# A change to a kernel

A Trainium2 kernel in raw Bass. Each change is traced through the code before it is run; then its result is given, and at the end why.

## The inputs

From the reference program:

~~~python
kernel_name = 'mk_adj_ffn_d1_adj_r2_adc160'
_drawn_inputs = setup_inputs
def setup_inputs(seed: int=0):
    np.random.seed(seed)
    _w = jnp.asarray
    def _rec_inputs():
        import jax
        import jax.numpy as jnp
        _gk = jax.random.key(seed)
        x = -0.0005207 + 1.001 * jax.random.normal(jax.random.fold_in(_gk, 1), (2048, 256), jnp.float32)
        _a = jax.random.bernoulli(jax.random.fold_in(_gk, 2), 0.00390625, (2048, 2048))
        adj = _a.astype(jnp.int32)
        return (x, adj)
    x, adj = _rec_inputs()
    def _L0_gnn_setup():
        import jax, jax.numpy as jnp
        import numpy as np
        HEAD_SIZE = 8
        QK_DIM = 256
        V_DIM = 256
        N = 2048
        ATT_DIM = QK_DIM // HEAD_SIZE
        SCALE = ATT_DIM ** (-0.5)
        NEG_FILL = jnp.float32(-9000000000000000.0)
        key = jax.random.key(seed)
        k1, k2, k3, k4 = jax.random.split(key, 4)
        x1 = jax.random.normal(k1, (N, QK_DIM), dtype=jnp.float32)
        x2 = jax.random.normal(k2, (N, QK_DIM), dtype=jnp.float32)
        v = jax.random.normal(k3, (N, V_DIM), dtype=jnp.float32)
        adj = jax.random.randint(k4, (N, N), 0, 2, dtype=jnp.int32)
        return {'x1': x1, 'x2': x2, 'v': v, 'adj': adj}
    _L0_gnn_all = _L0_gnn_setup()
    _L0_gnn_in = {k: v for k, v in _L0_gnn_all.items() if k in ('x2', 'v')}
    del _L0_gnn_all
    def _L0_ffn_setup():
        import jax, jax.numpy as jnp
        import numpy as np
        TOP_K = 2
        key = jax.random.key(seed)
        ks = jax.random.split(key, 7)
        B, S, D = (4, 2048, 256)
        E, H = (16, 4 * 256)
        s_in = 1.0 / np.sqrt(D)
        s_h = 1.0 / np.sqrt(H)
        return {'x': jax.random.normal(ks[0], (B, S, D), dtype=jnp.float32), 'Wg': jax.random.normal(ks[1], (D, E), dtype=jnp.float32) * s_in, 'bg': jnp.zeros((E,), dtype=jnp.float32), 'W1': jax.random.normal(ks[2], (E, D, H), dtype=jnp.float32) * s_in, 'b1': jnp.zeros((E, H), dtype=jnp.float32), 'W2': jax.random.normal(ks[3], (E, H, D), dtype=jnp.float32) * s_h, 'b2': jnp.zeros((E, D), dtype=jnp.float32)}
    _L0_ffn_all = _L0_ffn_setup()
    _L0_ffn_in = {k: v for k, v in _L0_ffn_all.items() if k in ('Wg', 'bg', 'W1', 'b1', 'W2', 'b2')}
    del _L0_ffn_all
    return {'x': x, 'adj': adj, 'L0_gnn_x2': _L0_gnn_in['x2'], 'L0_gnn_v': _L0_gnn_in['v'], 'L0_ffn_Wg': _L0_ffn_in['Wg'], 'L0_ffn_bg': _L0_ffn_in['bg'], 'L0_ffn_W1': _L0_ffn_in['W1'], 'L0_ffn_b1': _L0_ffn_in['b1'], 'L0_ffn_W2': _L0_ffn_in['W2'], 'L0_ffn_b2': _L0_ffn_in['b2']}
def setup_inputs(seed=0):
    import zlib
    import numpy as np
    out = dict(_drawn_inputs(seed))
    spreads = {'L0_ffn_bg': (0.0, 0.1), 'L0_ffn_b1': (0.0, 0.1), 'L0_ffn_b2': (0.0, 0.1)}
    factors = {}
    for name, (base, spread) in spreads.items():
        noise = np.random.default_rng([zlib.crc32(name.encode()), seed]).standard_normal(out[name].shape)
        drawn = base * np.exp(spread * noise) if base else spread * noise
        out[name] = jnp.asarray(drawn.astype(out[name].dtype))
    for name, factor in factors.items():
        out[name] = (out[name] * factor).astype(out[name].dtype)
    return out
~~~

## The kernel

This version passes the check below. Parts that the changes do not touch are left out, as marked.

~~~python
import math
from collections import namedtuple
from contextlib import ExitStack
import concourse.bass as bass
from concourse import mybir
F32, F32R, BF16, I32, U32 = mybir.dt.float32, mybir.dt.float32r, mybir.dt.bfloat16, mybir.dt.int32, mybir.dt.uint32
ALU = mybir.AluOpType
ACT = mybir.ActivationFunctionType
AX = mybir.AxisListType
Shared = namedtuple("Shared", "place banks ident ones ahead scattered t_done s_done pv_done x1_out")
KEYS_AT, SCORES_AT, PROBS_AT, VALUES_AT, ARENA = 0, 65536, 98304, 163840, 180224
Programs = namedtuple("Programs", "sync gpsimd scalar vector tensor")
def attention_stage(nc, ctx, shared, experts, x, adj, x2, v, wg, bg, x1, slots_x, first_rows, region):
    ident, ones, ahead, scattered = shared.ident, shared.ones, shared.ahead, shared.scattered
    t_done, s_done, pv_done, x1_out = shared.t_done, shared.s_done, shared.pv_done, shared.x1_out
    E = wg.shape[1]
    TOPK = 2
    N, D = x.shape
    H = 8
    DH = D // H
    P = 128
    NT = N // P
    KS = 3 * DH
    HALF = N // 2
    BANK = 512
    GRP = N // BANK
    BPG = BANK // P
    BATCH = 4
    SM = 4
    SCALE = DH ** -0.5
    MASKED = 9000000000000000.0
    EPS = 1e-5
    x_t = x.rearrange("(t p) d -> t p d", p=P)
# ... lines 34 to 39 left out
    DC = D // P
    REGION = region
    WIDTH = slots_x.shape[1]
    ID, WT = D, D + 1
    def sb(name, shape, dt):
        return ctx.enter_context(nc.sbuf_tensor(name, shape, dt))
    def sem(name):
        return ctx.enter_context(nc.semaphore(name))
    keysT = shared.place("keysT", [KS, H, N], F32R, KEYS_AT)
    scores = shared.place("scores", [P, SM, N], F32, SCORES_AT)
    probsT = shared.place("probsT", [P, H, NT, P], F32, PROBS_AT)
# ... lines 51 to 57 stand in the diff
    x_res = sb("x_res", [P, D], F32)
    att = sb("att", [P, D], F32)
# ... lines 60 to 65 left out
    nscale = sb("nscale", [P, NT], F32)
    stats = x1_sb[:, 0:6 * NT].rearrange("p (t c) -> p t c", c=6)
    veps, rstd, newton = (x1_sb[:, (6 + i) * NT:(7 + i) * NT] for i in range(3))
    wg_sb = sb("wg_sb", [P, DC, E], F32)
    bg_bc = sb("bg_bc", [P, E], F32)
    before = sb("before", [P, P], BF16)
    iota_e = sb("iota_e", [P, E], F32)
    y_mid = sb("y_mid", [P, D], F32)
    y_row = sb("y_row", [P, TOPK, WIDTH], F32)
    pad_id = sb("pad_id", [P, 1], F32)
    row_id = sb("row_id", [P, 1], F32)
# ... lines 77 to 83 stand in the diff
    y_veps, y_rstd, y_newton = (y_small[:, i:i + 1] for i in range(3))
    y_bits = sb("y_bits", [P, 1], I32)
# ... lines 86 to 88 left out
    top_at = sb("top_at", [P, TOPK], F32)
    pos = xn[:, TOPK * E:TOPK * E + E]
    at12 = xn[:, 0:TOPK * E].rearrange("p (k e) -> p k e", e=E)
# ... lines 92 to 97 left out
    x2_all = scores[:, 0:2, :].rearrange("p a n -> p (a n)").rearrange("p (t d) -> p t d", d=D)
    k_nat = [scores[:, 2 + i // 2, i % 2 * HALF:i % 2 * HALF + H * KS].rearrange("p (h c d) -> p h c d", c=3, d=DH)
             .bitcast(F32R) for i in range(4)]
    s_ps, t_ps, (o_ps, a_ps) = shared.banks[0:2], shared.banks[2:4], shared.banks[4:6]
    x_in, v_in, pads_ready, padded = sem("x_in"), sem("v_in"), sem("pads_ready"), sem("padded")
    pad_step, ids_ready = sem("pad_step"), sem("ids_ready")
    x2_in = [sem(f"x2_in{i}") for i in range(4)]
    ident_zero, ident_ready = sem("ident_zero"), sem("ident_ready")
    k_hi, k_split, k_tr, k_dve, k_act = sem("k_hi"), sem("k_split"), sem("k_tr"), sem("k_dve"), sem("k_act")
    ln_step, ln_ready = sem("ln_step"), sem("ln_ready")
# ... lines 108 to 114 stand in the diff
    den_ready, att_ready, x1_ready = sem("den_ready"), sem("att_ready"), sem("x1_ready")
    wg_in, stats_step, stats_ready = sem("wg_in"), sem("stats_step"), sem("stats_ready")
    route_step, pool_waited, row_normed = sem("route_step"), sem("pool_waited"), sem("row_normed")
    yT_done, yT_ev, lg_done, lg_ready = sem("yT_done"), sem("yT_ev"), sem("lg_done"), sem("lg_ready")
    picked, ranked, ranks_ready, slots_found = sem("picked"), sem("ranked"), sem("ranks_ready"), sem("slots_found")
    lg_step, centred = sem("lg_step"), sem("centred")
    diff_ready, ediff_ready, wt_step, wt_ready = sem("diff_ready"), sem("ediff_ready"), sem("wt_step"), sem("wt_ready")
# ... lines 122 to 127 stand in the diff
    WT_SUM, POS, AHEAD, WT_FIRST, CHOSEN, WT_SECOND, SLOTS = 21, 22, 23, 24, 26, 27, 28
    def routed(r, what):
        return SLOTS * (r - FAST) + what
    last_small = sb("last_small", [P, 2, 4], F32)
    last_of = sb("last_of", [P, 2, TOPK], U32)
    last_pos = sb("last_pos", [P, E], F32)
    last_chosen = sb("last_chosen", [P, TOPK, E], F32)
# ... lines 135 to 141 stand in the diff
    def copied(groups, it, h, g=GRP - 1):
        return (it * H + h) * len(groups) + sum(1 for i in groups if i <= g)
    FIRST, MID, LAST, DRAIN = range(4)
    def back(phase, it, h, d):
        if phase == FIRST and h < d or phase == DRAIN and h >= d:
            return None
        return (it, h - d) if h >= d else (it - 1, h - d + H)
    def wait(eng, s, value):
        if not isinstance(value, int) or value > 0:
            eng.wait_ge(s, value)
    def tiles(step):
        step(FIRST, 0, 0)
        for it in range(1, NT - 1):
            step(MID, it, it % 2)
        step(LAST, NT - 1, 1)
    def to_route(it):
        return None if isinstance(it, int) and it < 2 else it - 2
# ... lines 159 to 169 left out
    def sync(sp):
        sp.dma_start(x2_all[:, 0:4, :], x2_p[:, 0:4, :]).then_inc(x2_in[0], 16)
        sp.dma_start(x_q[:, :], x_t[0]).then_inc(xq_in, 16)
        for i in range(1, 4):
            sp.dma_start(x2_all[:, 4 * i:4 * i + 4, :], x2_p[:, 4 * i:4 * i + 4, :]).then_inc(x2_in[i], 16)
# ... lines 175 to 177 left out
        experts.load_biases(sp)
        sp.dma_start(bg_bc[:, :], bg.rearrange("(a e) -> a e", a=1).to_broadcast([P, E])).then_inc(wg_in, 16)
        def pad_regions():
            sp.wait_ge(pads_ready, 1)
            for e in range(E):
                row = e * REGION
                whole = first_rows // P * P
                sp.dma_start(slots_x[row:row + whole, :].rearrange("(c p) w -> p c w", p=P),
# ... lines 186 to 192 stand in the diff
                wait(sp, x1_ready, it - 1)
# ... lines 194 to 199 stand in the diff
        sp.dma_start(x_res[:, :], x_t[NT - 1]).then_inc(xr_in, 16)
        sp.wait_ge(t_done, GRP * (H * NT - 2))
        sp.wait_ge(s_done, 2 * H * NT)
        experts.load_weights(sp, 0)
        sp.wait_ge(t_done, GRP * H * NT)
        experts.load_weights(sp, 1)
        sp.wait_ge(x1_ready, NT)
        sp.dma_start(x1_t[NT - 1], x1_sb[:, :]).then_inc(x1_out, 16)
    def gpsimd(pool):
        pool.dma_start(masks[0][:, :], adj_t[0]).then_inc(adj_in, 16)
        nc.gpsimd.memset(ident[:, :], 0.0).then_inc(ident_zero, 1)
# ... lines 211 to 213 left out
        pool.wait_ge(ident_zero, 1)
        nc.gpsimd.affine_select(out=ident[:, :], in_=ident[:, :], compare_op=ALU.not_equal, fill=1.0, base=0,
# ... lines 216 to 246 stand in the diff
        nc.gpsimd.memset(y_row[:, :, WT + 1:WIDTH], 0.0)
        nc.gpsimd.iota(row_id[:, :], pattern=[[0, 1]], base=0, channel_multiplier=1, allow_small_or_imprecise_dtypes=True)
# ... lines 249 to 257 left out
        def chain(r, first):
            n = [2 + first]
            def do(ins):
# ... lines 261 to 263 left out
                pool.sem_inc(pool_waited, 1)
# ... lines 265 to 290 left out
        def scatter(r):
            do = chain(r, NORM + PICK)
            pool.wait_ge(ranks_ready, r + 1)
            pool.sem_inc(pool_waited, 1)
# ... lines 295 to 300 left out
            pool.sem_inc(slots_found, 1)
# ... lines 302 to 304 left out
            pool.sem_inc(pool_waited, 1)
            for k in range(TOPK):
                pool.indirect_dma_start(out=slots_x[:, :], out_offset=bass.IndirectOffsetOnAxis(ap=slot_of[:, k:k + 1], axis=0),
                                        in_=y_row[:, k, :], in_offset=None).then_inc(scattered, 16)
        def tile(phase, it, odd):
            r = to_route(it)
# ... lines 311 to 320 stand in the diff
                wait(pool, x1_out, 16 * (it - 1))
# ... lines 322 to 327 stand in the diff
            pool.wait_ge(last_step, routed(r, RSTD))
            if i == 0:
                pool.wait_ge(scattered, 16 * TOPK * r)
            else:
                pool.wait_ge(pads_zero, 1)
            pool.sem_inc(pool_waited, 1)
            row_at = row_id if i == 0 else last_row_id
            nc.gpsimd.tensor_copy(rows[:, :, ID:ID + 1].bitcast(I32), row_at[:, :].unsqueeze(1).to_broadcast([P, TOPK, 1])
                                  ).then_inc(ids_ready, 1)
            tt(rows[:, 0, 0:D], last_mid[i][:, :], rstd_at.to_broadcast([P, D]), ALU.mult)
            tt(rows[:, 1, 0:D], last_mid[i][:, :], rstd_at.to_broadcast([P, D]), ALU.mult).then_inc(row_normed, 1)
        def last_scatter(r):
            i = r - FAST
# ... lines 341 to 343 left out
            pool.sem_inc(pool_waited, 1)
            for k in range(TOPK):
# ... lines 346 to 352 stand in the diff
        last_rows_of(NT - 2)
        last_scatter(NT - 2)
        experts.clear_rows(pool)
        last_rows_of(NT - 1)
        last_scatter(NT - 1)
# ... lines 358 to 374 stand in the diff
            act.wait_ge(x2_in[q], 16)
            for t in keys_of(q):
                key_high(t)
                if t - 2 in ACT_KEYS:
# ... lines 379 to 391 stand in the diff
                if two is not None and not (phase == FIRST and h == 2):
                    copy_group(*two, 0)
                    copy_group(*two, 1)
                prev = back(phase, it, h, 1)
                if prev is not None:
# ... lines 397 to 399 left out
                    nc.scalar.activation(buf, buf, ACT.Exp, bias=row_min[:, 1, g % 4:g % 4 + 1], scale=-1.0,
                                         accum_out=row_sum[:, bass.ds(t * H + g, 1)]).then_inc(exp_done, 1)
                if phase == FIRST and h == 1:
                    copy_group(it, 0, 0)
                    copy_group(it, 0, 1)
                if h == 6 and to_route(it) is not None:
                    weigh(to_route(it))
# ... lines 407 to 419 stand in the diff
            wait(act, t_done, GRP * (H * t + g) + grp + 1)
            if not (isinstance(t, int) and t == 0):
                act.wait_ge(pv_done, 2 * t - 1 + g // BATCH)
            nc.scalar.copy(probsT[:, g, BPG * grp:BPG * grp + BPG, :],
# ... lines 424 to 448 left out
    def vector(dve):
# ... lines 450 to 464 left out
        def inverse_root(at, step):
            var, root, new = veps[:, at], rstd[:, at], newton[:, at]
            if step == 0:
                ln(nc.vector.tensor_scalar(var, mean_var[:, at, 1], EPS, None, ALU.add))
                ln(nc.vector.tensor_scalar(new.bitcast(I32), var.bitcast(I32), 1, None, ALU.logical_shift_right))
                ln(nc.vector.tensor_scalar(root.bitcast(I32), new.bitcast(I32), -1.0, float(0x5f3759df), ALU.mult, ALU.add))
                return
            ln(nc.vector.tensor_tensor(new, root, root, ALU.mult))
            ln(nc.vector.tensor_tensor(new, new, var, ALU.mult))
            ln(nc.vector.tensor_scalar(new, new, -0.5, 1.5, ALU.mult, ALU.add))
            ln(nc.vector.tensor_tensor(root, root, new, ALU.mult))
            if step == 3:
                nc.vector.tensor_scalar(nscale[:, at], root, -SCALE, None, ALU.mult).then_inc(ln_ready, 1)
# ... lines 478 to 480 left out
        for step in range(2):
            inverse_root(slice(0, 1), step)
        counted = 1
        for t in range(NT):
# ... lines 485 to 491 left out
            if t in LN_AT:
                if counted == 1:
                    dve.wait_ge(x_in, 16)
                for i in range(counted, counted + LN_STEP):
# ... lines 496 to 501 stand in the diff
        def find_stats(r, step):
            if step == 0:
# ... lines 504 to 506 left out
            dve.wait_ge(stats_step, 4 * r + step if step < 3 else 4 * r + step - 1)
            if step == 1:
                wait(dve, row_normed, r)
                dve.sem_inc(dve_waited, 1)
                nc.vector.bn_aggr(out=y_mv[:, :], in_=y_stats[:, :]).then_inc(stats_step, 1)
            elif step == 2:
                wait(dve, yT_done, r)
                dve.sem_inc(dve_waited, 1)
                nc.vector.tensor_scalar(y_mid[:, :], x1_sb[:, :], y_mv[:, 0:1], None, ALU.subtract).then_inc(centred, 1)
                nc.vector.tensor_scalar(y_veps, y_mv[:, 1:2], EPS, None, ALU.add).then_inc(stats_step, 1)
            elif step == 4:
                dve.sem_inc(dve_waited, 1)
# ... lines 519 to 573 left out
        def tile(phase, it, odd):
            for h in range(H):
                u = H * it + h
                if phase != DRAIN:
# ... lines 578 to 581 left out
                    dve.sem_inc(dve_waited, 1)
# ... lines 583 to 586 left out
                if phase != DRAIN:
                    dve.wait_ge(s_done, 2 * u + 2)
                    dve.wait_ge(mask_done, 2 * it + 2)
                    dve.wait_ge(first_min, u + 1)
                    dve.sem_inc(dve_waited, 1)
                    dve.sem_inc(dve_waited, 1)
# ... lines 593 to 596 left out
                if phase == FIRST and h == 1:
                    for i in range(1, NT):
# ... lines 599 to 607 stand in the diff
                    slot_free(dve, t, g)
                    if phase == FIRST and g == H - 1 or phase == MID and isinstance(it, int) and it == 1 and g == H - 1:
                        dve.wait_ge(padded, 16 * 2 * E)
                    copy_group(t, g, 2)
                if phase != FIRST and h == 7:
                    dve.wait_ge(exp_done, H * it)
                    wait(dve, att_ready, it - 1)
                    nc.vector.reciprocal(r_den[:, :], row_sum[:, bass.ds((it - 1) * H, H)]).then_inc(den_ready, 1)
# ... lines 616 to 618 left out
                    nc.vector.tensor_tensor(att[:, :].rearrange("p (h d) -> p h d", d=DH),
                                            a_ps[:, 0:D].rearrange("p (h d) -> p h d", d=DH),
                                            r_den[:, :].unsqueeze(2).to_broadcast([P, H, DH]), ALU.mult).then_inc(att_ready, 1)
# ... lines 622 to 626 left out
                if phase != FIRST and h in (1, 5):
# ... lines 628 to 630 left out
                    nc.vector.tensor_copy(out=outT[:, h // BATCH, :], in_=o_ps[:, 0:P]).then_inc(outT_ev, 1)
        def after(r, what):
            dve.wait_ge(last_step, routed(r, what))
            dve.sem_inc(dve_waited, 1)
        def last_stats(r):
            i = r - FAST
            var = last_small[:, i, 0:1]
# ... lines 638 to 641 left out
            if i == 0:
# ... lines 643 to 649 stand in the diff
        def last_root(r):
            i = r - FAST
            var, root, new, half = (last_small[:, i, c:c + 1] for c in range(4))
            after(r, VEPS)
            nc.vector.tensor_scalar(y_bits[:, :], var.bitcast(I32), 1, None, ALU.logical_shift_right).then_inc(last_step, 1)
            nc.vector.tensor_scalar(half, var, -0.5, None, ALU.mult).then_inc(last_step, 1)
# ... lines 656 to 670 left out
        def last_picks(r):
# ... lines 672 to 674 left out
            nc.vector.scalar_tensor_tensor(out=lg[:, :], in0=a_ps[:, DC * P:DC * P + E], scalar=last_small[:, i, 1:2], in1=bg_bc[:, :],
                                           op0=ALU.mult, op1=ALU.add).then_inc(last_step, 1)
# ... lines 677 to 680 left out
            nc.vector.tensor_tensor(diff[:, :], top8[:, 1:2], top8[:, 0:1], ALU.subtract).then_inc(last_step, 1)
            after(r, AT)
            nc.vector.tensor_copy(top_at[:, :], top8_at[:, 0:TOPK]).then_inc(last_step, 1)
            dve.wait_ge(slots_found, FAST)
            after(r, AT_FP)
            for k in range(TOPK):
                nc.vector.tensor_scalar(pick[:, k, :], iota_e[:, :], top_at[:, k:k + 1], None, ALU.is_equal).then_inc(last_step, 1)
# ... lines 688 to 705 stand in the diff
            for k in range(TOPK):
                nc.vector.tensor_tensor_reduce(out=last_chosen[:, k, :], in0=pick[:, k, :], in1=last_pos[:, :], scale=1.0, scalar=0.0,
                                               op0=ALU.mult, op1=ALU.add, accum_out=last_fp[:, k:k + 1]).then_inc(last_step, 1)
            after(r, WT_FIRST)
            nc.vector.tensor_tensor(rows[:, 1, WT:WT + 1], ediff[:, :], rows[:, 0, WT:WT + 1], ALU.mult).then_inc(last_step, 1)
# ... lines 711 to 716 left out
        def copy_out(half):
            dve.wait_ge(pv_done, 2 * NT - 1 + half)
            dve.wait_ge(o_tr, NT - 1)
            nc.vector.tensor_copy(out=outT[:, half, :], in_=o_ps[:, 0:P]).then_inc(outT_ev, 1)
# ... lines 721 to 728 left out
        dve.wait_ge(exp_done, H * NT)
# ... lines 730 to 735 stand in the diff
        nc.vector.tensor_tensor(att[:, :].rearrange("p (h d) -> p h d", d=DH), a_ps[:, 0:D].rearrange("p (h d) -> p h d", d=DH),
                                r_den[:, :].unsqueeze(2).to_broadcast([P, H, DH]), ALU.mult).then_inc(att_ready, 1)
        dve.wait_ge(att_ready, NT)
# ... lines 739 to 741 left out
        last_stats(NT - 1)
# ... lines 743 to 772 stand in the diff
                    keys_copied(pe, NT - 1)
            else:
                wait(pe, row_ready, u)
            for c in range(HALF // BANK):
                m = half * HALF + c * BANK
                last = nc.tensor.matmul(s_ps[half][:, c * BANK:c * BANK + BANK], queriesT[:, h, :], keysT[:, h, m:m + BANK],
                                        start=True, stop=True)
            last.then_inc(s_done, 1)
# ... lines 781 to 794 left out
        def value_products(t, half, quarter, last=False):
# ... lines 796 to 814 left out
        def transpose_rows(r, queries):
            pe.wait_ge(centred, r + 1)
            pe.wait_ge(q_ev, queries)
            pe.wait_ge(att_ready, r + 1)
            if isinstance(r, int) and r > FAST:
                pe.wait_ge(last_step, routed(r - 1, AHEAD))
            else:
                wait(pe, ranks_ready, r)
            mid = last_mid[max(r - FAST, 0)] if isinstance(r, int) else y_mid
            for k in range(DC):
                last = nc.tensor.transpose(a_ps[:, k * P:k * P + P], mid[:, k * P:k * P + P], ident[:, :])
            last.then_inc(yT_done, 1)
# ... lines 827 to 834 left out
        def rank(r):
            if isinstance(r, int) and r >= FAST:
                pe.wait_ge(last_step, routed(r, PICKS))
            else:
                pe.wait_ge(picked, r + 1)
                pe.wait_ge(lg_step, 3 * r + 1)
            nc.tensor.matmul(a_ps[:, DC * P:DC * P + E], before[:, :], picks[:, :], start=True, stop=True)
# ... lines 842 to 848 stand in the diff
                last = nc.tensor.transpose(a_ps[:, half * P:half * P + P], outT[:, half, :], ident[:, :])
            last.then_inc(o_tr, 1)
        pe.wait_ge(ident_ready, 1)
        for q in range(4):
            for t in keys_of(q):
# ... lines 854 to 856 left out
                for h in range(H):
                    last = nc.tensor.transpose(s_ps[t % 2][0:KS, h * P:h * P + P],
# ... lines 859 to 865 stand in the diff
            for h in range(H):
                ahead = phase in (FIRST, MID) or phase == LAST and h < H - 1
                nxt = (it, h + 1) if h < H - 1 else (it + 1, 0)
                prev = back(phase, it, h, 2)
                if prev is not None and not (phase == FIRST and h == 2):
# ... lines 871 to 875 left out
                products = phase == DRAIN and h < 6 or phase == MID or phase == LAST or phase == FIRST and h >= 6
                t, half = (it, 0) if h >= 6 else (it - 1, 0 if h < 2 else 1)
                if products:
                    value_products(t, half, (h - 6) % 4)
                if prev is not None:
# ... lines 881 to 895 stand in the diff
        tiles(tile)
        last = NT - 1
# ... lines 898 to 904 stand in the diff
        transpose_probs(last, H - 1, 0)
        transpose_probs(last, H - 1, 1)
# ... lines 907 to 918 stand in the diff
FirstSteps = namedtuple("FirstSteps", "load_biases load_weights split_up_high split_up_low order_consts clear_rows")
def expert_stage(nc, ctx, shared, x1, w1, b1, w2, b2, slots_x, block_rows, region):
    ahead, scattered, ident2 = shared.ahead, shared.scattered, shared.ident
    pv_done, x1_out = shared.pv_done, shared.x1_out
    N, D = x1.shape
    E, _, HID = w1.shape
    P = 128
    NT = N // P
    TOPK = 2
    B = block_rows
    DC = D // P
    HC = HID // P
    BANK = 512
    WIDTH = slots_x.shape[1]
# ... lines 933 to 936 left out
    SORTED = E - FIXED
# ... lines 938 to 942 left out
    PIECES = 2
# ... lines 944 to 958 left out
    def sb(name, shape, dt):
        return ctx.enter_context(nc.sbuf_tensor(name, shape, dt))
    def sem(name):
        return ctx.enter_context(nc.semaphore(f"expert_{name}"))
    def carve(at, *tensors):
        parts = []
        for name, rows, shape, dt in tensors:
# ... lines 966 to 1003 left out
    turn = sb("turn", [1, SORTED], F32)
# ... lines 1005 to 1013 left out
    step, table_ready, pool_waited = sem("step"), sem("table_ready"), sem("pool_waited2")
# ... lines 1015 to 1022 left out
    def wait(eng, s, value):
        if not isinstance(value, int) or value > 0:
            eng.wait_ge(s, value)
# ... lines 1026 to 1084 left out
    def split_up_low(dve, k):
        up_low(dve, 0, 0, k)
# ... lines 1087 to 1183 left out
    def scalar(act):
# ... lines 1185 to 1208 left out
        def add_weighted(s, i, written):
            parts = pieces(s if isinstance(s, int) else E)
            for q, (_, rows) in enumerate(parts):
                act.wait_ge(yb_done, written + len(parts))
                act.wait_ge(meta_done, s + 1)
                half = q // 2 * D
# ... lines 1215 to 1219 left out
        for piece in range(PIECES):
# ... lines 1221 to 1224 left out
        experts = {}
# ... lines 1226 to 1244 left out
        for q, (_, rows) in enumerate(pieces(E - 1)):
# ... lines 1246 to 1261 left out
    def vector(dve):
# ... lines 1263 to 1319 left out
        def down_low(s, i, piece):
            n = W2C // PIECES
            cols = slice(W1C + piece * n, W1C + piece * n + n)
            dve.wait_ge(w2_hi, PIECES * s + piece + 1)
            tt(w_lo[:, i, cols], w_raw[:, i, cols], w_hi[:, i, cols].bitcast(F32), ALU.subtract).then_inc(w2_lo, 1)
        def x_low(s, i):
            n = columns(s)
            for k in range(DC):
                dve.wait_ge(x_hi, DC * s + k + 1)
                tt(xT_lo[:, i, k, 0:n], xt_ps[k][:, 0:n], xT_hi[:, i, k, 0:n].bitcast(F32), ALU.subtract).then_inc(x_lo, 1)
        def split_hidden(s, i, c):
# ... lines 1331 to 1335 left out
            tt(hT_lo[:, i, c, 0:n], hid[:, c % 2, 0:n], hT_hi[:, i, c, 0:n].bitcast(F32), ALU.subtract).then_inc(h_lo, 1)
        order_experts()
        dve.wait_ge(b_tr, 1)
        nc.vector.tensor_copy(out=b1T[:, :], in_=yT_ps[0][:, 0:E * HC])
# ... lines 1340 to 1348 stand in the diff
                if c in (1, 2) and s > 0:
                    down_low(s, s % 2, c - 1)
# ... lines 1351 to 1383 left out
    def tensor(pe):
# ... lines 1385 to 1388 left out
        def transpose_rows(s, i, loaded):
            pe.wait_ge(sx_in[i], loaded)
            wait(pe, x_lo, DC * s)
            for k in range(DC):
                for q, (at, _) in enumerate(pieces(s if isinstance(s, int) else E)):
                    last = nc.tensor.transpose(xt_ps[k][:, at:at + P], x_in[:, i, q, k * P:k * P + P], ident2[:, :])
                last.then_inc(xt_done, 1)
        def up(s, i, c):
# ... lines 1397 to 1401 left out
            for t, (w, x, k) in enumerate(terms):
                at = k * HID + c * P
# ... lines 1404 to 1406 left out
        def down(s, i, c):
# ... lines 1408 to 1414 left out
            for k in range(DC):
                for t, (w, x) in enumerate(((w_hi, hT_hi), (w_hi, hT_lo), (w_lo, hT_hi))):
                    at = W1C + c * D + k * P
# ... lines 1418 to 1458 left out
def layer(nc, x, adj, x2, v, wg, bg, w1, b1, w2, b2, out):
    P = 128
    N, D = x.shape
    E = w1.shape[0]
    rows = 5 * P // 2
    region = N + rows
    slots_x = nc.dram_tensor("slots_x", [E * region, D + 4], F32).ap()
    ctx = ExitStack()
    with ctx:
        def sb(name, shape, dt):
            return ctx.enter_context(nc.sbuf_tensor(name, shape, dt))
        def sem(name):
            return ctx.enter_context(nc.semaphore(name))
# ... lines 1472 to 1476 left out
        shared = Shared(place, banks, sb("ident", [P, P], F32), sb("ones", [P, P], BF16),
                        sb("ahead", [P, E], F32), sem("scattered"), sem("t_done"), sem("s_done"), sem("pv_done"), sem("x1_out"))
        first, experts = expert_stage(nc, ctx, shared, out, w1, b1, w2, b2, slots_x, rows, region)
# ... lines 1480 to 1516 left out
~~~

## The check

Each version is built for the chip and then run in the instruction-level simulator with its race detector on. The run must end, and the outputs must be finite and agree with the reference within bounds. A version can fail by a data race, a semaphore race, a deadlock, NaN or inf, wrong values, a read of memory that it has not written, or a refusal by the build. The simulator fills memory that was never written with NaN and refuses most reads of bytes that still belong to an earlier tile.

## Change 1, to the kernel above

~~~diff
--- before.py
+++ after.py
@@ -51,7 +51,9 @@
     values = shared.place("values", [P, NT, D], F32, VALUES_AT)
     masks = [sb(f"mask{i}", [P, N], BF16) for i in range(2)]
     queriesT = sb("queriesT", [KS, H, P], F32R)
-    q_nat = sb("q_nat", [P, H, 3, DH], F32R)
+    q_both = sb("q_both", [P, 2 * BANK], F32R)
+    q_nat = q_both[:, 0:BANK].rearrange("p (i s c d) -> p i s c d", s=2, c=2, d=DH)
+    q_held = q_both[:, BANK:2 * BANK]
     x_q = sb("x_q", [P, D], F32)
     x_mid = sb("x_mid", [P, D], F32)
     xn = sb("xn", [P, D], F32)
@@ -77,7 +79,7 @@
     ediff = sb("ediff", [P, 1], F32)
     wt_sum = sb("wt_sum", [P, 1], F32)
     diff = sb("diff", [P, 1], F32)
-    yT = sb("yT", [P, DC * P], F32)
+    yT = q_both[:, 2 * BANK - DC * P:2 * BANK].bitcast(F32)
     y_stats = sb("y_stats", [P, 6], F32)
     y_mv = sb("y_mv", [P, 2], F32)
     y_small = sb("y_small", [P, 8], F32)
@@ -108,7 +110,8 @@
     adj_in, xq_in, xr_in = sem("adj_in"), sem("xq_in"), sem("xr_in")
     mask_done, dve_waited = sem("mask_done"), sem("dve_waited")
     xn_done, hi_done, q_split = sem("xn_done"), sem("hi_done"), sem("q_split")
-    q_tr, q_ev = sem("q_tr"), sem("q_ev")
+    q_tr, q_ev, q_dup = sem("q_tr"), sem("q_ev"), sem("q_dup")
+    q_in = [sem(f"q_in{i}") for i in range(2)]
     first_min, row_ready, exp_done = sem("first_min"), sem("row_ready"), sem("exp_done")
     dve_ev, act_ev = sem("dve_ev"), sem("act_ev")
     outT_ev, o_tr = sem("outT_ev"), sem("o_tr")
@@ -122,6 +125,7 @@
     consts_ready = sem("consts_ready")
     last_step, last_id, pads_zero = sem("last_step"), sem("last_id"), sem("pads_zero")
     root_done = sem("root_done")
+    seeded, root_step = sem("seeded"), sem("root_step")
     FAST = NT - 2
     STATS, AGGR, VEPS, BITS, HALVED, SEED = range(1, 7)
     RSTD, LOGITS, TOP, AT, DIFF, AT_FP, PICK, PICKS = 12, 13, 14, 15, 16, 17, 19, 20
@@ -135,7 +139,7 @@
     last_fp = sb("last_fp", [P, TOPK], F32)
     last_row_id = sb("last_row_id", [P, 1], F32)
     last_mid = (y_mid, x_mid)
-    last_rows = (y_row, q_nat[:, :, :, :].rearrange("p h c d -> p (h c d)")[:, 0:TOPK * WIDTH].bitcast(F32)
+    last_rows = (y_row, q_both[:, 0:TOPK * WIDTH].bitcast(F32)
                  .rearrange("p (k w) -> p k w", w=WIDTH))
     DVE_GROUPS = (2,)
     ACT_GROUPS = (0, 1, 3)
@@ -186,7 +190,7 @@
                              pad_row.unsqueeze(1).to_broadcast([P, whole // P, WIDTH])).then_inc(padded, 16)
                 sp.dma_start(slots_x[row + whole:row + first_rows, :], pad_row[0:first_rows - whole, :]).then_inc(padded, 16)
         def tile(phase, it, odd):
-            if phase in (FIRST, MID):
+            if phase == MID:
                 wait(sp, xn_done, it + 1)
                 sp.dma_start(x_q[:, :], x_t[it + 1]).then_inc(xq_in, 16)
             if phase != FIRST:
@@ -194,6 +198,8 @@
                 sp.dma_start(x_res[:, :], x_t[it - 1]).then_inc(xr_in, 16)
                 wait(sp, x1_ready, it)
                 sp.dma_start(x1_t[it - 1], x1_sb[:, :]).then_inc(x1_out, 16)
+        sp.wait_ge(xn_done, 1)
+        sp.dma_start(x_q[:, :], x_t[1]).then_inc(xq_in, 16)
         pad_regions()
         tiles(tile)
         sp.wait_ge(x1_ready, NT - 1)
@@ -216,31 +222,46 @@
                                 pattern=[[-1, P]], channel_multiplier=1).then_inc(ident_ready, 1)
         pool.wait_ge(pad_step, 1)
         nc.gpsimd.tensor_copy(pad_row[:, ID:ID + 1].bitcast(I32), pad_id[:, :]).then_inc(pads_ready, 1)
+        def other_roots():
+            at = slice(1, NT)
+            var, root, new = veps[:, at], rstd[:, at], newton[:, at]
+            pool.wait_ge(seeded, 1)
+            for turn in range(3):
+                nc.gpsimd.tensor_tensor(new, root, root, ALU.mult).then_inc(root_step, 1)
+                pool.wait_ge(root_step, 4 * turn + 1)
+                nc.gpsimd.tensor_tensor(new, new, var, ALU.mult).then_inc(root_step, 1)
+                pool.wait_ge(root_step, 4 * turn + 2)
+                nc.gpsimd.tensor_scalar(new, new, -0.5, 1.5, ALU.mult, ALU.add).then_inc(root_step, 1)
+                pool.wait_ge(root_step, 4 * turn + 3)
+                nc.gpsimd.tensor_tensor(root, root, new, ALU.mult).then_inc(root_step, 1)
+                pool.wait_ge(root_step, 4 * turn + 4)
+            nc.gpsimd.tensor_scalar(nscale[:, at], root, -SCALE, None, ALU.mult).then_inc(ln_ready, 1)
         def split_queries(t):
             wait(pool, xq_in, 16 * t + 16)
             if isinstance(t, int) and t < 2:
                 pool.wait_ge(ln_ready, t + 1)
-            wait(pool, q_split, t)
+            wait(pool, q_split, 2 * t)
             row = [P, D]
             nc.gpsimd.tensor_tensor(out=x_mid[:, :], in0=x_q[:, :], in1=mean_var[:, bass.ds(t, 1), 0].to_broadcast(row),
                                     op=ALU.subtract).then_inc(xn_done, 1)
             wait(pool, xn_done, t + 1)
-            wait(pool, q_tr, 2 * t)
+            wait(pool, q_tr, t)
             scale = nscale[:, bass.ds(t, 1)].to_broadcast(row)
             nc.gpsimd.tensor_tensor(out=xn[:, :], in0=x_mid[:, :], in1=scale, op=ALU.mult)
-            for c in range(2):
-                nc.gpsimd.tensor_tensor(out=q_nat[:, :, c, :], in0=x_mid[:, :].rearrange("p (h d) -> p h d", d=DH),
-                                        in1=nscale[:, bass.ds(t, 1)].unsqueeze(2).to_broadcast([P, H, DH]),
+            for s in range(2):
+                nc.gpsimd.tensor_tensor(out=q_nat[:, :, s, 0, :], in0=x_mid[:, s * P:s * P + P].rearrange("p (i d) -> p i d", d=DH),
+                                        in1=nscale[:, bass.ds(t, 1)].unsqueeze(2).to_broadcast([P, BATCH, DH]),
                                         op=ALU.mult).then_inc(hi_done, 1)
             wait(pool, hi_done, 2 * t + 2)
-            nc.gpsimd.tensor_tensor(out=q_nat[:, :, 2, :], in0=xn[:, :].rearrange("p (h d) -> p h d", d=DH),
-                                    in1=q_nat[:, :, 0, :].bitcast(F32), op=ALU.subtract).then_inc(q_split, 1)
+            for s in range(2):
+                nc.gpsimd.tensor_tensor(out=q_nat[:, :, s, 1, :], in0=xn[:, s * P:s * P + P].rearrange("p (i d) -> p i d", d=DH),
+                                        in1=q_nat[:, :, s, 0, :].bitcast(F32), op=ALU.subtract).then_inc(q_split, 1)
         for q in range(4):
             if q == 2:
                 split_queries(0)
             for t in keys_of(q):
                 pool.wait_ge(k_hi, 2 * t + 2)
-                nc.gpsimd.tensor_tensor(out=k_nat[t % 4][:, :, 1, :], in0=x2_all[:, t, :].rearrange("p (h d) -> p h d", d=DH),
+                nc.gpsimd.tensor_tensor(out=k_nat[t % 4][:, :, 2, :], in0=x2_all[:, t, :].rearrange("p (h d) -> p h d", d=DH),
                                         in1=k_nat[t % 4][:, :, 0, :].bitcast(F32), op=ALU.subtract).then_inc(k_split, 1)
         nc.gpsimd.memset(ones[:, :], 1.0)
         nc.gpsimd.memset(before[:, :], 1.0).then_inc(route_step, 1)
@@ -311,10 +332,14 @@
             if phase in (FIRST, MID):
                 wait(pool, row_ready, H * it)
                 pool.dma_start(masks[1 - odd][:, :], adj_t[it + 1]).then_inc(adj_in, 16)
+                if phase == FIRST:
+                    other_roots()
                 split_queries(it + 1)
             if r is not None:
                 normalise(r)
                 pick_experts(r)
+            if phase in (FIRST, MID):
+                place_queries(it + 1)
             if phase != FIRST:
                 wait(pool, xr_in, 16 * it)
                 wait(pool, att_ready, it)
@@ -322,6 +347,15 @@
                 nc.gpsimd.tensor_tensor(out=x1_sb[:, :], in0=att[:, :], in1=x_res[:, :], op=ALU.add).then_inc(x1_ready, 1)
             if r is not None:
                 scatter(r)
+        def place_queries(t):
+            pool.wait_ge(q_ev, 3 + t)
+            for half in range(2):
+                if half:
+                    pool.wait_ge(s_done, 2 * H * t)
+                at, heads = 2 * DH * half, slice(BATCH * half, BATCH * half + BATCH)
+                held = q_held.rearrange("p (h n) -> p h n", n=P)
+                pool.dma_start(queriesT[0:2 * DH, heads, :], held[at:at + 2 * DH, :, :]).then_inc(q_in[half], 16)
+                pool.dma_start(queriesT[2 * DH:KS, heads, :], held[at:at + DH, :, :]).then_inc(q_in[half], 16)
         def last_rows_of(r):
             i = r - FAST
             rows, rstd_at = last_rows[i], last_small[:, i, 1:2]
@@ -346,7 +380,8 @@
                 pool.indirect_dma_start(out=slots_x[:, :], out_offset=bass.IndirectOffsetOnAxis(ap=last_of[:, i, k:k + 1], axis=0),
                                         in_=last_rows[i][:, k, :], in_offset=None).then_inc(scattered, 16)
         tiles(tile)
-        pool.wait_ge(q_tr, 2 * NT)
+        pool.wait_ge(q_tr, NT)
+        pool.wait_ge(q_in[1], 32 * (NT - 1))
         nc.gpsimd.memset(last_rows[1][:, :, WT + 1:WIDTH], 0.0).then_inc(pads_zero, 1)
         ts(last_row_id[:, :], row_id[:, :], float(P), None, ALU.add).then_inc(last_id, 1)
         pool.wait_ge(last_id, 1)
@@ -358,17 +393,23 @@
     def scalar(act):
         def key_high(t):
             wait(act, k_tr, t - 3)
-            for c in (0, 2):
+            for c in (0, 1):
                 nc.scalar.copy(k_nat[t % 4][:, :, c, :], x2_all[:, t, :].rearrange("p (h d) -> p h d", d=DH)).then_inc(k_hi, 1)
         def copy_keys(t):
             act.wait_ge(k_tr, t + 1)
             nc.scalar.copy(keysT[:, :, t * P:t * P + P], s_ps[t % 2][0:KS, :].rearrange("p (h n) -> p h n", n=P)
                            ).then_inc(k_act, 1)
-        def copy_queries(t, half):
-            wait(act, q_tr, 2 * t + half + 1)
-            wait(act, s_done, 2 * (H * (t - 1) + BATCH * half + BATCH))
-            nc.scalar.copy(queriesT[:, BATCH * half:BATCH * half + BATCH, :],
-                           a_ps[0:KS, :].rearrange("p (h n) -> p h n", n=P)).then_inc(q_ev, 1)
+        def first_queries(half):
+            act.wait_ge(q_tr, 1)
+            at = 2 * DH * half
+            nc.scalar.copy(queriesT[0:2 * DH, BATCH * half:BATCH * half + BATCH, :],
+                           a_ps[at:at + 2 * DH, :].rearrange("p (h n) -> p h n", n=P)).then_inc(q_ev, 1)
+            if half:
+                nc.scalar.copy(queriesT[2 * DH:KS, BATCH:H, :], a_ps[at:at + DH, :].rearrange("p (h n) -> p h n", n=P)
+                               ).then_inc(q_ev, 1)
+        def hold_queries(t):
+            act.wait_ge(q_tr, t + 1)
+            nc.scalar.copy(q_held, a_ps[:, :]).then_inc(q_ev, 1)
         act.wait_ge(ident_ready, 1)
         nc.scalar.activation(ediff[:, :], ident[:, 0:1], ACT.Exp)
         for q in range(4):
@@ -379,13 +420,13 @@
                     copy_keys(t - 2)
         if NT - 2 in ACT_KEYS:
             copy_keys(NT - 2)
-        copy_queries(0, 0)
+        first_queries(0)
         if NT - 1 in ACT_KEYS:
             copy_keys(NT - 1)
         def tile(phase, it, odd):
             for h in range(H):
-                if phase in (FIRST, MID, LAST) and h == 1:
-                    copy_queries(it, 1)
+                if phase == FIRST and h == 1:
+                    first_queries(1)
                 if h == 3 and to_route(it) is not None:
                     copy_rows(to_route(it))
                 two = back(phase, it, h, 2)
@@ -407,13 +448,14 @@
                 if two is not None:
                     copy_group(*two, 3)
                 if phase in (FIRST, MID) and h == 5:
-                    copy_queries(it + 1, 0)
+                    hold_queries(it + 1)
         def weigh(r):
             act.wait_ge(diff_ready, r + 1)
             wait(act, wt_ready, r)
             nc.scalar.activation(ediff[:, :], diff[:, :], ACT.Exp).then_inc(ediff_ready, 1)
         def copy_rows(r):
             act.wait_ge(yT_done, r + 1)
+            act.wait_ge(q_in[1], 32 * min(r + 2, NT - 1))
             wait(act, lg_done, r)
             nc.scalar.copy(yT[:, :], a_ps[:, 0:DC * P]).then_inc(yT_ev, 1)
         def copy_group(t, g, grp):
@@ -496,6 +538,9 @@
                     last = nc.vector.bn_stats(out=stats[:, i, :], in_=x_all[:, i, :])
                 counted += LN_STEP
         ln(last)
+        dve.wait_ge(q_tr, 1)
+        nc.vector.tensor_copy(out=queriesT[2 * DH:KS, 0:BATCH, :], in_=a_ps[0:DH, :].rearrange("p (h n) -> p h n", n=P)
+                              ).then_inc(q_dup, 1)
         def slot_free(eng, t, g):
             if not (isinstance(t, int) and t == 0):
                 eng.wait_ge(pv_done, 2 * t - 1 + g // BATCH)
@@ -599,9 +644,7 @@
                         last = nc.vector.bn_aggr(out=mean_var[:, i, :], in_=stats[:, i, :])
                     ln(last)
                     inverse_root(slice(1, NT), 0)
-                if phase == FIRST and h in (2, 3):
-                    for step in ((1,), (2, 3))[h - 2]:
-                        inverse_root(slice(1, NT), step)
+                    dve.sem_inc(seeded, 1)
                 prev = back(phase, it, h, 2)
                 if prev is not None:
                     t, g = prev
@@ -643,7 +686,7 @@
                 dve.wait_ge(row_normed, r)
                 dve.wait_ge(yT_done, r)
             else:
-                dve.wait_ge(q_split, NT)
+                dve.wait_ge(q_split, 2 * NT)
             after(r, AGGR)
             nc.vector.tensor_scalar(last_mid[i][:, :], x1_sb[:, :], y_mv[:, 0:1], None, ALU.subtract).then_inc(centred, 1)
             nc.vector.tensor_scalar(var, y_mv[:, 1:2], EPS, None, ALU.add).then_inc(last_step, 1)
@@ -688,18 +731,17 @@
             after(r, PICK)
             nc.vector.tensor_tensor(picks[:, :], pick[:, 0, :], pick[:, 1, :], ALU.add).then_inc(last_step, 1)
         def last_slots(r):
-            i = r - FAST
-            rows = last_rows[i]
             dve.wait_ge(ediff_ready, r + 1)
             dve.sem_inc(dve_waited, 1)
             nc.vector.tensor_scalar(wt_sum[:, :], ediff[:, :], 1.0, None, ALU.add).then_inc(last_step, 1)
-            if i == 0:
-                experts.split_up_low(dve, 0)
             dve.wait_ge(ranked, r + 1)
             dve.sem_inc(dve_waited, 1)
             nc.vector.tensor_tensor(last_pos[:, :], a_ps[:, DC * P:DC * P + E], ahead[:, :], ALU.add).then_inc(last_step, 1)
             after(r, POS)
             nc.vector.tensor_tensor(ahead[:, :], ahead[:, :], a_ps[:, DC * P + E:DC * P + 2 * E], ALU.add).then_inc(last_step, 1)
+        def last_slot_numbers(r):
+            i = r - FAST
+            rows = last_rows[i]
             dve.wait_ge(ids_ready, r + 1)
             after(r, WT_SUM)
             nc.vector.reciprocal(rows[:, 0, WT:WT + 1], wt_sum[:, :]).then_inc(last_step, 1)
@@ -730,6 +772,7 @@
         nc.vector.reciprocal(r_den[:, :], row_sum[:, (NT - 1) * H:NT * H]).then_inc(den_ready, 1)
         last_slots(NT - 2)
         copy_out(1)
+        last_slot_numbers(NT - 2)
         dve.wait_ge(den_ready, NT)
         dve.wait_ge(o_tr, NT)
         dve.wait_ge(x1_ready, NT - 1)
@@ -743,30 +786,30 @@
         last_root_by_table(NT - 1)
         last_picks(NT - 1)
         last_slots(NT - 1)
+        last_slot_numbers(NT - 1)
+        experts.split_up_low(dve, 0)
         experts.split_up_low(dve, 1)
         dve.wait_ge(last_step, routed(NT - 1, SLOTS))
     def tensor(pe):
-        def transpose_queries(t, half):
-            pe.wait_ge(q_split, t + 1)
-            pe.wait_ge(hi_done, 2 * t + 2)
-            if half == 0:
-                wait(pe, q_ev, 2 * t)
-                if to_route(t - 1) is not None:
-                    pe.wait_ge(lg_step, 3 * (t - 3) + 1)
-            else:
-                wait(pe, att_ready, t - 1)
-                if to_route(t - 1) is not None:
-                    pe.wait_ge(ranks_ready, t - 2)
-                pe.wait_ge(q_ev, 2 * t + 1)
+        def transpose_queries(t):
+            pe.wait_ge(q_split, 2 * t + 2)
+            if to_route(t - 1) is not None:
+                pe.wait_ge(lg_step, 3 * (t - 3) + 1)
+            wait(pe, q_ev, 2 + t if t else 0)
             for i in range(BATCH):
-                last = nc.tensor.transpose(a_ps[0:KS, i * P:i * P + P],
-                                           q_nat[:, BATCH * half + i, :, :].bitcast(F32).rearrange("p c d -> p (c d)"),
-                                           ident[:, :])
+                last = nc.tensor.transpose(a_ps[:, i * P:i * P + P],
+                                           q_nat[:, i, :, :, :].bitcast(F32).rearrange("p s c d -> p (s c d)"), ident[:, :])
             last.then_inc(q_tr, 1)
         def score(t, h, half):
             u = H * t + h
             if half == 0:
-                pe.wait_ge(q_ev, 2 * t + 1 + h // BATCH)
+                if t:
+                    pe.wait_ge(q_in[h // BATCH], 32 * t)
+                elif h < BATCH:
+                    pe.wait_ge(q_ev, 1)
+                    pe.wait_ge(q_dup, 1)
+                else:
+                    pe.wait_ge(q_ev, 3)
                 wait(pe, first_min, u)
                 if isinstance(t, int) and t == 0:
                     keys_copied(pe, NT - 2)
@@ -842,7 +885,7 @@
             nc.tensor.matmul(a_ps[:, DC * P + E:DC * P + 2 * E], ones[:, :], picks[:, :], start=True, stop=True).then_inc(ranked, 1)
         def transpose_out(phase, t):
             pe.wait_ge(outT_ev, 2 * t + 2)
-            pe.wait_ge(q_ev, 2 * NT if phase in (LAST, DRAIN) else 2 * t + 5)
+            pe.wait_ge(q_ev, 2 + NT if phase in (LAST, DRAIN) else 5 + t)
             if phase != DRAIN and to_route(t + 1) is not None:
                 rank(to_route(t + 1))
             for half in range(2):
@@ -859,7 +902,7 @@
                                                k_nat[t % 4][:, h, :, :].bitcast(F32).rearrange("p c d -> p (c d)"), ident[:, :])
                 last.then_inc(k_tr, 1)
             if q == 2:
-                transpose_queries(0, 0)
+                transpose_queries(0)
         score(0, 0, 0)
         score(0, 0, 1)
         def tile(phase, it, odd):
@@ -881,15 +924,13 @@
                     transpose_probs(*prev, 2)
                     transpose_probs(*prev, 3)
                 if h == 2 and to_route(it) is not None:
-                    transpose_rows(to_route(it), 2 * NT if phase == DRAIN else 2 * it + 2)
+                    transpose_rows(to_route(it), 3 + it)
                 if h == 3 and to_route(it) is not None:
                     find_logits(to_route(it))
                 if phase in (FIRST, MID) and h == 5:
-                    transpose_queries(it + 1, 0)
+                    transpose_queries(it + 1)
                 if phase != FIRST and h == 6:
                     transpose_out(phase, it - 1)
-                if phase != DRAIN and h == 0:
-                    transpose_queries(it, 1)
                 if ahead:
                     score(*nxt, 0)
                     score(*nxt, 1)
@@ -898,7 +939,7 @@
         transpose_probs(last, H - 2, 0)
         transpose_probs(last, H - 2, 1)
         value_products(last, 0, 2)
-        transpose_rows(last - 1, 2 * NT)
+        transpose_rows(last - 1, 2 + NT)
         transpose_probs(last, H - 2, 2)
         transpose_probs(last, H - 2, 3)
         find_logits(last - 1)
@@ -907,12 +948,11 @@
         transpose_probs(last, H - 1, 2)
         transpose_probs(last, H - 1, 3)
         value_products(last, 0, 3)
+        rank(last - 1)
         for quarter in range(4):
             value_products(last, 1, quarter, last=True)
-            if quarter == 1:
-                rank(last - 1)
         transpose_out(DRAIN, last)
-        transpose_rows(last, 2 * NT)
+        transpose_rows(last, 2 + NT)
         find_logits(last)
         rank(last)
     return Programs(sync, gpsimd, scalar, vector, tensor)
@@ -1340,9 +1380,9 @@
         nc.vector.tensor_copy(out=b2T[:, :], in_=yT_ps[1][:, 0:E * DC]).then_inc(b_ready, 1)
         for k in range(DC):
             up_low(dve, 1, 1, k)
-        for piece in range(PIECES):
-            down_low(0, 0, piece)
+        down_low(0, 0, 0)
         x_low(0, 0)
+        down_low(0, 0, 1)
         for s in range(E):
             for c in range(HC):
                 split_hidden(s, s % 2, c)
~~~

### Trace

1. Hunks in order.
- `q_nat` becomes `q_both` [P, 1024], viewed as `q_nat` (cols 0–511) and `q_held` (512–1023).
- `yT` becomes cols 768–1023 of `q_both`.
- New semaphores: `q_dup`, `q_in[0..1]`, `seeded`, `root_step`.
- `last_rows[1]` is `q_both` cols 0–519.
- Sync loads `x_t[1]` before `pad_regions`.
- Pool gains `other_roots` and `place_queries` (DMA `q_held` to `queriesT`); `q_split` counts 2 per tile; the low key part moves to c=2.
- Pool waits `q_tr` NT and `q_in[1]` 480 before its pads.
- Scalar: `first_queries`, `hold_queries`, and an extra wait in `copy_rows`.
- Vector: a `q_dup` copy; Newton steps leave; `last_slots` is split; `split_up_low(dve, 0)` moves to the end.
- Tensor: one `transpose_queries` per tile, new `q_ev` targets, `rank(last - 1)` earlier.
- Expert vector: `x_low(0, 0)` moves between the two `down_low` calls.

2. Space. Old: 8·3·32·4 = 3072 bytes plus `yT` 1024 bytes. New: 1024·4 = 4096. No growth.

3. Layout. A transpose of `q_nat[:, i]` puts s·64 + c·32 + d on partitions, so half s of `a_ps` holds (hi, lo) of head 4s+i in columns i·128. `queriesT` rows are then hi, lo, hi; the third comes from `held[at:at + DH]`. Keys are hi, hi, lo, from `for c in (0, 1)` and pool's `[:, :, 2, :]`. Products: hi·hi + lo·hi + hi·lo, the same three terms as before.

4. First tile. `first_queries(0)` writes rows 0–63 of heads 0–3 (`q_ev` 1); DVE writes rows 64–95 (`q_dup` 1). `score(0,0)` waits for both. `first_queries(1)` makes `q_ev` 3, which `score(0,4)` awaits. Every byte read is written first. Shifts go between partition starts 0 and 64.

5. Is DVE's read of `a_ps[0:DH]` a bank conflict with ACT's read of `a_ps[0:64]`? Both wait only on `q_tr` 1, and nothing orders them. The Trainium skill's PSUM page says reads against reads by two engines in one bank and quadrant collide on the chip. In the simulator the bytes are only read. The passing code already has a stronger overlap: `transpose_out` issues `rank` and then transposes into cols 0–255 of `a_ps`, while DVE may still be reading cols 256 up after `ranked`. No wait stands between, so a check on unordered bank access alone would already have refused that. The residual risk is noted.

6. `q_ev` counts: 3 after tile 0's queries, then `hold_queries(t)` gives 3+t, ending at 18. `transpose_queries(1)` waits 3, `(2)` waits 4. `place_queries(t)` waits 3+t. `transpose_out` in tile it waits 5+(it−1) = 4+it, the hold of it+1. LAST waits 18. `transpose_rows` waits 3+it, and 18 at it=15. All agree.

7. Other readers of `a_ps` before `transpose_queries(it+1)` at h=5. The removed waits were `att_ready` t−1 and `ranks_ready` t−2. At it≥2, `transpose_rows(it-2)` earlier on PE waits `att_ready` it−1 and `ranks_ready` it−2, which cover tile it−1's h=6 writes. At it=1 neither exists yet. Logits are covered by `lg_step`. `q_dup` is covered because `score(0,0)` precedes `transpose_queries(1)`. The dropped `hi_done` wait is implied, since pool waits it before raising `q_split`.

8. `queriesT` overwrite. Half 0 of place(t) follows hold(t), which follows `q_tr` t+1, raised on PE after scores (t−1, 0..5); matmuls complete in order. Half 1 waits `s_done` 16t, all of tile t−1. Readers wait `q_in[h // BATCH]` 32t, two DMAs of 16. Can increments of t+1 meet a wait for t? place(t+1) follows hold(t+1), which follows PE's waits on both `q_in` at 32t, so no. A float32r destination counts as a cast by the DMA page and needs GpSimd; `pool.dma_start` is that queue.

9. `q_held` reuse. Hold(it+1) overwrites after `q_tr`, hence after PE passed both `q_in` waits for it. `copy_rows(r)` writes `yT`: it waits `q_in[1]` 32·it itself, while `q_in[0]` is met through `yT_done`, raised after `score(it,0)`. PE's read of `yT` at h=3 precedes `transpose_queries(it+1)`, which gates the next hold.

10. `last_rows[1]` touches `q_held` cols 0–7, and pool waits only `q_in[1]` at 480. Is the half 0 DMA of tile 15 ordered? Pool's LAST tile waits `att_ready` 15, produced after `transpose_out` at h=6 of tile 15, after PE waited `q_in[0]` 480 in `score(15,0)`. The chain closes it. Col 519 stays below `yT` at 768.

11. Deadlock around pool. In tile it, pool runs pick_experts, then place(it+1). `rank` at PE h=6 already needs `picked`, and `score(it,7)` follows it, so picks never depend on later work. Half 0 needs hold at ACT h=5; half 1 needs `score(it,7)`, issued at h=6; `score(it+1,0)` at h=7 needs half 0 only. Attention is waited after placing. `copy_rows` at it=2 wants `q_in[1]` 64, issued in tile 1. No cycle.

12. `other_roots`. DVE's `ln(...)` is handed an issued instruction in a dependent chain whose old step 3 read `root` straight after; so it must wait afterwards, and `dve.sem_inc(seeded, 1)` follows completion. The body of `ln` is left out. Pool waits between its own steps and does three turns, as before; `ln_ready` becomes 2 before `split_queries(1)`. Slice 0's final steps are left out and unaltered. x1 is written to those bytes later by pool itself.

13. Sync: `x_t[1]` waits `xn_done` 1; MID sends `x_t[2]`..`x_t[15]`. Pool wants 16t+16. Counts match.

14. Tail. `rank(last - 1)` needs PICKS from DVE. `copy_out(0)` needs `pv_done` 31, given by half 0 before the rank; `pv_done` is raised per half, so the skipped quarters supplied nothing. `copy_out(1)` follows `last_slots(NT - 2)`, which needs `ranked`, so picks still precede. `last_step` order stays 21, 22, 23, then 24–28, since `copy_out` raises none. `ids_ready` comes from pool without needing `copy_out(1)`. `q_split` totals 32 = 2·NT, guarding `x_mid`.

15. Both `split_up_low` calls keep their order; their body's waits are left out, but no printed wait consumes the low halves earlier. In the expert stage, `x_low` needs `x_hi`, from PE transposes whose only DVE wait is `x_lo` 0; `w2_lo` order is kept.

16. Weighing. No printed fault survives. The riskiest new access is the reuse of `q_held` by the DMAs, `yT` and `last_rows[1]`, closed by `pe.wait_ge(q_in[h // BATCH], 32 * t)` with `act.wait_ge(q_in[1], ...)`. The unordered PSUM reads of step 5 are the main doubt. The forecast is a pass.

Verdict before the run: it passes the check (chance of passing: 77 in 100).

### Result

The version failed with a data race.

~~~text
PsumBankConflict: PSUM bank conflict (core 0): DVE READ(ps5) and the earlier Activation READ(ps5) both use PSUM bank 7, partitions 0-31, and nothing orders them: the earlier instruction is Activation instruction #40 and engine DVE is only synchronized with Activation instructions through #36.
Prior Instruction I-3130 : ACT TensorCopy wait:S[q_tr]>=1 out=[dt.float32r@queriesT_set:[[1024, 64], [1, 512]]] in=[dt.float32@ps5_set:[[512, 64], [1, 512]]]  update:S[q_ev]++1
Current Instruction I-6744 : DVE TensorCopy wait:S[q_tr]>=1 out=[dt.float32r@queriesT_set+65536:[[1024, 32], [1, 512]]] in=[dt.float32@ps5_set:[[512, 32], [1, 512]]]  update:S[q_dup]++1
~~~

## Trying a fix

Step 5 found the pair: ACT `first_queries(0)` (I-3130, Activation #40) and DVE's `q_dup` copy (I-6744) both read `a_ps` (ps5, bank 7), partitions 0-31, behind `q_tr` 1. DVE is synchronized only through #36. A repair can order DVE after #40, whose update is `q_ev` 1.

~~~diff
--- before.py
+++ after.py
@@ -539,5 +539,5 @@
                 counted += LN_STEP
         ln(last)
-        dve.wait_ge(q_tr, 1)
+        dve.wait_ge(q_ev, 1)
         nc.vector.tensor_copy(out=queriesT[2 * DH:KS, 0:BATCH, :], in_=a_ps[0:DH, :].rearrange("p (h n) -> p h n", n=P)
                               ).then_inc(q_dup, 1)
~~~

`q_ev` 1 completes the ACT read and, since ACT waited for `q_tr` 1, also covers the PE transposes. `first_queries(1)` then reads only partitions 64-127, and ACT never waits for `q_dup`, so no cycle forms. Later `q_ev` increments come from ACT in order. `hold_queries(1)` follows PE's `q_dup` wait. The remaining risk is a fault hidden behind this one, in the new DMAs, `seeded` or the tail. A pass is more likely than not. Chance of passing: 76 in 100.

The patched version passed the check.

The pass confirms that ordering DVE's copy after `first_queries(0)` removes the reported conflict, and that no second fault shows in the check; it was not run on a chip. That no cycle forms also rests on what Activation and PE need from DVE before `first_queries(0)`, in key-stage lines that are partly left out; the run ended, which bears it out. The patch cures the fault: DVE still reads the bank, but after Activation. It gives up the overlap of these two copies. Activation could instead make the third copy itself, as `first_queries(1)` already does for heads 4 to 7; that was not run.

## Why change 1 failed

Two engines that access one PSUM bank × quadrant need an order between them, reads against reads included: the message applies this, and the Trainium skill's PSUM page states it. Before the change, Activation alone copied the transposed queries, in `copy_queries`.

On a chip, per that page, overlapping ScalarE and VectorE reads raise `PSUM_COLLISION` (status 1004) and mostly return wrong data; whether these two copies would overlap in time was not run.

The trace in hindsight. Step 5 found the exact pair, and even cited the page that condemns it, then dismissed it. It assumed that "In the simulator the bytes are only read" makes read against read harmless to the check. The check runs with a race detector, and the message shows that the detector counts two unordered reads of one PSUM bank as a conflict.

Its second support was not established. In `transpose_out` the output transposes do follow `rank` on PE with no wait between, but the DVE lines that read the ranks inside the loop are left out, and a wait there could order the read against the transposes. In the printed tail `last_slots(NT - 2)` reads the ranks before `copy_out(1)` raises `outT_ev`, which `transpose_out` waits for. An inference from unseen lines was used to override a stated rule.

Step 16 then carried the doubt but still forecast a pass; its "No printed fault survives" is false, since both reads and their waits are printed. The counts that the other steps give for `q_ev`, `q_in` and `q_split` agree with the printed waits, and the patched version passed with them unchanged.

To carry over. When a change makes a second engine access a PSUM bank that another engine accesses, check that waits, direct or through other engines, order the two in every quadrant they share: two reads of one bank and quadrant conflict as surely as a read and a write.
